# A change to a kernel

A Trainium2 kernel in raw Bass for eight cores. Each change is traced through the code before it is run; then its result is given, and at the end why.

## The inputs

From the reference program:

~~~python
kernel_name = 'mk_seq_postln_d1_jaxref_1024_450b25'
~~~

The reference program's inputs, by name, type and shape, before any split over the cores:

~~~text
L0_attn_input_tensor: float32 [8, 4096, 1024]
L0_attn_ln_gamma: float32 [1024]
L0_attn_ln_beta: float32 [1024]
L0_attn_W_in: float32 [1024, 4232]
L0_attn_b_in: float32 [4232]
L0_attn_A_log: float32 [8]
L0_attn_D_skip: float32 [8]
L0_attn_dt_bias: float32 [8]
L0_attn_W_out: float32 [2048, 1024]
L0_attn_b_out: float32 [1024]
L0_ffn_U1: float32 [1024, 256]
L0_ffn_V1: float32 [256, 4096]
L0_ffn_b1: float32 [4096]
L0_ffn_U2: float32 [4096, 256]
L0_ffn_V2: float32 [256, 1024]
L0_ffn_b2: float32 [1024]
~~~

## The kernel

This version passes the check below.

~~~python
import numpy as np
from contextlib import ExitStack
import concourse.bass as bass
import concourse.mybir as mybir
from concourse.bass import AP
from concourse.bass_utils import run_bass_kernel_spmd
F32 = mybir.dt.float32
I32 = mybir.dt.int32
AF = mybir.ActivationFunctionType
ALU = mybir.AluOpType
D = 1024
SEQ = 4096
HEADS = 8
T = 512
NT = SEQ // T
NC = 4
EPS = 1e-5
RING = 4
WZ, WX, WO, WU1, WVU, WV2 = 0, 8, 16, 24, 25, 33
def build_nc():
    nc = bass.Bass("TRN2", target_bir_lowering=False)
    ctx = ExitStack()
    def din(name, shape):
        return nc.dram_tensor(name, shape, F32, kind="ExternalInput")
    dx = din("x", [SEQ, D])
    dxf = din("xf", [8, 128, SEQ])
    dw = din("wst", [34, 128, 2048])
    dwbc = din("wbc", [128, 8, 128])
    dwdt = din("wdt", [128, 8, 8])
    dbz = din("bz", [128, 16])
    dbx = din("bx", [1, 2048])
    dbB = din("bB", [64, 1])
    dbC = din("bC", [64, 1])
    dbdt = din("bdt", [8, 1])
    ddtb = din("dtb", [8, 1])
    dbo = din("bo", [1, 1024])
    db1 = din("b1", [128, 32])
    db2 = din("b2", [1, 1024])
    dgam = din("gam", [128, 8])
    dbet = din("bet", [128, 8])
    dalog = din("alog", [8, 1])
    ddsk = din("dsk", [1, 8])
    dident = din("ident", [128, 128])
    dmask = din("mask", [128, 384])
    dones = din("onesc", [128, 256])
    dout = nc.dram_tensor("out", [SEQ, D], F32, kind="ExternalOutput")
    dscr = nc.dram_tensor("scr", [2, 8, T], F32, kind="Internal")
    def sb(name, *shape):
        return ctx.enter_context(nc.sbuf_tensor(name, list(shape), F32))
    uT = [sb("uT0", 128, 8, T), sb("uT1", 128, 8, T)]
    xst = [sb("xst0", 128, 1024), sb("xst1", 128, 1024)]
    r = sb("r", 128, NC, 1024)
    sz = [sb("sz0", 128, 4, T), sb("sz1", 128, 4, T)]
    xs = [sb("xs0", 128, NC, 512), sb("xs1", 128, NC, 512)]
    M = [sb("M0", 128, 2, 2, 384), sb("M1", 128, 2, 2, 384)]
    W = sb("W", 128, 2, 2, 384)
    abc = [sb("abc0", 128, 2, T), sb("abc1", 128, 2, T)]
    MV = [sb("MV0", 128, T), sb("MV1", 128, T)]
    el = [sb("el0", 128, 2), sb("el1", 128, 2)]
    Gm = sb("Gm", 128, 2, 384)
    DI = sb("DI", 128, 8, 128)
    hS = sb("hS", 128, 4, 256)
    ring = sb("ring", 128, RING, 2048)
    wbc = sb("wbcS", 128, 8, 128)
    wdt = sb("wdtS", 128, 8, 8)
    PT = sb("PT", 128, 2, T)
    Hs = [sb("Hs0", 128, T), sb("Hs1", 128, T)]
    bxb = sb("bxb", 128, 2048)
    bob = sb("bob", 128, 1024)
    b2b = sb("b2b", 128, 1024)
    BfT = sb("BfT", 64, T)
    C2 = sb("C2", 128, T)
    aT = sb("aT", 8, T)
    stk = sb("stk", 128, T)
    atm = sb("atm", 128, NC, 96)
    Btm = sb("Btm", 128, NC, 64)
    Bw = [sb("Bw0", 128, NC, 2, 64), sb("Bw1", 128, NC, 2, 64)]
    ident = sb("identS", 128, 128)
    mask = sb("maskS", 128, 384)
    ones = sb("onesS", 128, 256)
    bz = sb("bzS", 128, 16)
    b1 = sb("b1S", 128, 32)
    gam = sb("gamS", 128, 8)
    bet = sb("betS", 128, 8)
    bBs = sb("bBS", 64, 1)
    bCs = sb("bCS", 128, 1)
    bdt = sb("bdtS", 8, 1)
    dtb = sb("dtbS", 8, 1)
    Acol = sb("Acol", 8, 1)
    Dbc = sb("Dbc", 128, 8)
    bst = sb("bst", 128, NC, 2, 6)
    mv = sb("mv", 128, NC, 2)
    rs = sb("rs", 128, NC)
    nm = sb("nm", 128, NC)
    nv = sb("nv", 128, NC)
    nt = sb("nt", 128, NC)
    Wf = W[:].rearrange("p a b c -> p (a b c)")
    dtx, dtn, dtl = Wf[0:8, 0:512], Wf[0:8, 512:1024], Wf[0:8, 1024:1536]
    wT = dtl
    Rb, Mb = xst[0][:, 0:512], xst[0][:, 512:1024]
    QT = PT
    PS = ctx.enter_context(nc.psum_tensor("PS", [128, 4096], F32))
    def ps(bank, n=512, off=0, p0=0, pn=128):
        return PS[p0:p0 + pn, bank * 512 + off:bank * 512 + off + n]
    def sem(name):
        return ctx.enter_context(nc.semaphore(name))
    pe_lnb, pe_dt, pe_bc, pe_z, pe_atm, pe_btm, pe_g = (
        sem(n) for n in ("pe_lnb", "pe_dt", "pe_bc", "pe_z", "pe_atm", "pe_btm", "pe_g"))
    pe_t, pe_p, pe_h, pe_q, pe_f, pe_xs, pe_y, pe_hinc, pe_o = (
        sem(n) for n in ("pe_t", "pe_p", "pe_h", "pe_q", "pe_f", "pe_xs", "pe_y", "pe_hinc", "pe_o"))
    v_pro, v_st, v_dg, v_na, v_bc, v_a, v_stk, v_gb = (
        sem(n) for n in ("v_pro", "v_st", "v_dg", "v_na", "v_bc", "v_a", "v_stk", "v_gb"))
    v_x1T, v_e, v_mv, v_m, v_qt, v_xs, v_f, v_out, v_g, v_h, v_o, v_x1 = (
        sem(n) for n in ("v_x1T", "v_e", "v_mv", "v_m", "v_qt", "v_xs", "v_f", "v_out", "v_g", "v_h",
                         "v_o", "v_x1"))
    s_pro, s_l, s_w, s_z, s_e, s_mv, s_p, s_gelu, s_rm, s_uT = (
        sem(n) for n in ("s_pro", "s_l", "s_w", "s_z", "s_e", "s_mv", "s_p", "s_gelu", "s_rm", "s_uT"))
    g_bw, g_b2, g_u = (sem(n) for n in ("g_bw", "g_b2", "g_u"))
    d_res, d_out, d_scr, d_r, d_xf = (sem(n) for n in ("d_res", "d_out", "d_scr", "d_r", "d_xf"))
    d_xst = [sem("d_xst%d" % i) for i in range(2)]
    d_abc = [sem("d_abc%d" % i) for i in range(2)]
    d_w = [sem("d_w%d" % i) for i in range(RING)]
    n_res = 19
    stream = []
    for j in range(NT + 1):
        if j < NT:
            stream += [(WZ, pe_z, 16 * j + 2), (WZ + 1, pe_z, 16 * j + 4)]
        if j:
            stream += [(WU1, pe_p, 2 * j)]
            stream += [(WVU + g, pe_q, 32 * (j - 1) + 4 * g + 4) for g in range(8)]
            stream += [(WV2, pe_f, 4 * j)]
        if j < NT:
            stream += [(WX + i, pe_xs, 16 * j + 4) for i in range(2)]
            for q in range(1, 4):
                stream += [(WZ + 2 * q + i, pe_z, 16 * j + 4 * q + 2 * i + 2) for i in range(2)]
                stream += [(WX + 2 * q + i, pe_xs, 16 * j + 4 * q + 4) for i in range(2)]
                stream += [(WO + 2 * (q - 1) + i, pe_o, 16 * j + 4 * q) for i in range(2)]
            stream += [(WO + 6 + i, pe_o, 16 * j + 16) for i in range(2)]
    def sync_program(e):
        for dst, src in (
            (ident[:], dident.ap()), (ones[:], dones.ap()), (gam[:], dgam.ap()), (bet[:], dbet.ap()),
            (wdt[:], dwdt.ap()), (wbc[:], dwbc.ap()), (bz[:], dbz.ap()), (bBs[:], dbB.ap()),
            (bCs[0:64], dbC.ap()), (bCs[64:128], dbC.ap()), (bdt[:], dbdt.ap()), (dtb[:], ddtb.ap()),
            (Acol[:], dalog.ap()), (Dbc[:], AP(ddsk, 0, [[0, 128], [1, 8]])), (mask[:], dmask.ap()),
            (bxb[:], AP(dbx, 0, [[0, 128], [1, 2048]])), (bob[:], AP(dbo, 0, [[0, 128], [1, 1024]])),
            (b2b[:], AP(db2, 0, [[0, 128], [1, 1024]])), (b1[:], db1.ap()),
        ):
            e.dma_start(out=dst, in_=src).then_inc(d_res, 16)
        for n, (place, _, _) in enumerate(stream):
            if n >= RING:
                _, done, count = stream[n - RING]
                e.wait_ge(done, count)
            e.dma_start(out=ring[:, n % RING], in_=AP(dw, place * 128 * 2048, [[2048, 128], [1, 2048]])).then_inc(
                d_w[n % RING], 16)
        e.wait_ge(d_out, 16 * NC * NT)
    def tensor_program(e):
        taken = 0
        def slot():
            nonlocal taken
            n = taken
            taken += 1
            e.wait_ge(d_w[n % RING], 16 * (n // RING + 1))
            return ring[:, n % RING]
        def ln_broadcast(j):
            e.wait_ge(v_dg, j + 1)
            if j:
                e.wait_ge(v_h, 8 * (j - 1) + 2)
            e.matmul(ps(6), ones[:, 0:128], Wf[:, 0:512], start=True, stop=True)
            e.matmul(ps(7), ones[:, 0:128], Wf[:, 512:1024], start=True, stop=True).then_inc(pe_lnb, 1)
        def dt_and_bc(j):
            e.wait_ge(s_uT, 8 * j + 8)
            if j:
                e.wait_ge(v_h, 8 * j)
            for k in range(8):
                mm = e.matmul(ps(6, pn=8), wdt[:, k, :], uT[j % 2][:, k, :], start=(k == 0), stop=(k == 7))
            mm.then_inc(pe_dt, 1)
            for k in range(8):
                mm = e.matmul(ps(7), wbc[:, k, :], uT[j % 2][:, k, :], start=(k == 0), stop=(k == 7))
            mm.then_inc(pe_bc, 1)
        def z_group(j, q):
            for i in range(4):
                n = 16 * j + 4 * q + i
                if i % 2 == 0:
                    w = slot()
                if i >= 2:
                    e.wait_ge(s_z, n - 1)
                elif q == 0 and j:
                    e.wait_ge(v_o, 16 * (j - 1) + 15)
                elif q == 1 and j:
                    e.wait_ge(v_f, 4 * (j - 1) + 3)
                elif q == 1:
                    e.wait_ge(s_z, n - 1)
                elif q >= 2:
                    e.wait_ge(v_o, 16 * j + 4 * (q - 2) + 3)
                for k in range(8):
                    o = (i % 2) * 1024 + k * 128
                    mm = e.matmul(ps(i % 2), w[:, o:o + 128], uT[j % 2][:, k, :], start=(k == 0), stop=(k == 7))
                mm.then_inc(pe_z, 1)
        def chain(j):
            e.wait_ge(v_bc, j + 1)
            if j:
                e.wait_ge(v_g, 8 * j)
            for c in range(NC):
                mm = e.transpose(ps(4, 64, c * 64), BfT[:, c * 128:(c + 1) * 128], ident[0:64, 0:64])
            mm.then_inc(pe_btm, 1)
            for b in range(2):
                bank = 7 if b == 0 else 5
                s0, s1, te = b * 256, b * 256 + 128, b * 256 + 256
                e.matmul(ps(bank, 256), BfT[:, s0:s1], C2[0:64, s0:te], start=True, stop=True)
                mm = e.matmul(ps(bank, 128, 256), BfT[:, s1:te], C2[0:64, s1:te], start=True, stop=True)
            mm.then_inc(pe_g, 1)
            e.wait_ge(v_stk, j + 1)
            for c in range(NC):
                mm = e.transpose(ps(6, 96, c * 96), stk[0:96, c * 128:(c + 1) * 128], ident[0:96, 0:96])
            mm.then_inc(pe_atm, 1)
        def ffn(j):
            x1T = uT[j % 2]
            e.wait_ge(v_x1, 4 * j + 4)
            for f in range(8):
                if f >= 4:
                    e.wait_ge(v_x1T, 8 * j + f - 3)
                elif f < 2 and j + 1 < NT:
                    e.wait_ge(s_z, 16 * (j + 1) + 3 + f)
                for c in range(NC):
                    mm = e.transpose(ps(f % 4, 128, c * 128), r[:, c, f * 128:(f + 1) * 128], ident[:])
                mm.then_inc(pe_t, 1)
            w = slot()
            if j + 1 < NT:
                e.wait_ge(v_gb, j + 2)
            for mt in range(2):
                for k in range(8):
                    e.wait_ge(v_x1T, 8 * j + k + 1)
                    o = k * 256 + mt * 128
                    mm = e.matmul(ps(4 + mt), w[:, o:o + 128], x1T[:, k, :], start=(k == 0), stop=(k == 7))
                mm.then_inc(pe_p, 1)
            e.wait_ge(s_p, 2 * j + 2)
            ws = {}
            def hidden(m):
                if m % 4 == 0:
                    ws[m // 4] = slot()
                if m >= 4:
                    e.wait_ge(s_gelu, 32 * j + m - 3)
                for k in range(2):
                    o = (m % 4) * 256 + k * 128
                    mm = e.matmul(ps(m % 4), ws[m // 4][:, o:o + 128], PT[:, k, :], start=(k == 0), stop=(k == 1))
                mm.then_inc(pe_h, 1)
            def second(m):
                e.wait_ge(s_gelu, 32 * j + m + 1)
                for mt in range(2):
                    o = 1024 + (m % 4) * 256 + mt * 128
                    mm = e.matmul(ps(6 + mt), ws[m // 4][:, o:o + 128], Hs[m % 2][:], start=(m == 0), stop=(m == 31))
                mm.then_inc(pe_q, 1)
            hidden(0)
            for m in range(1, 32):
                hidden(m)
                second(m - 1)
            second(31)
        def ffn_out(j, w):
            e.wait_ge(v_qt, j + 1)
            for c in range(NC):
                if c >= 2:
                    e.wait_ge(v_f, 4 * j + c - 1)
                for n2 in range(2):
                    for k2 in range(2):
                        o = k2 * 1024 + n2 * 512
                        mm = e.matmul(ps((0 if c % 2 == 0 else 4) + n2), QT[:, k2, c * 128:(c + 1) * 128],
                                      w[:, o:o + 512], start=(k2 == 0), stop=(k2 == 1))
                mm.then_inc(pe_f, 1)
        def x_chunk(j, q, c, w):
            n = 16 * j + 4 * q + c
            if c >= 2:
                e.wait_ge(v_xs, n - 1)
            elif q == 1:
                e.wait_ge(v_xs, n - 1)
            elif q >= 2:
                e.wait_ge(v_o, 16 * j + 4 * (q - 2) + 4)
            for k in range(8):
                o = (k % 4) * 512
                mm = e.matmul(ps(2 + c % 2), uT[j % 2][:, k, c * 128:(c + 1) * 128], w[k // 4][:, o:o + 512],
                              start=(k == 0), stop=(k == 7))
            mm.then_inc(pe_xs, 1)
        def x_group(j, q):
            w = [slot(), slot()]
            for c in range(NC):
                x_chunk(j, q, c, w)
        def ssm(j, q, b):
            n = 8 * j + 2 * q + b
            X, m, ts = xs[q % 2], M[q % 2], slice(b * 256, (b + 1) * 256)
            e.wait_ge(v_xs, 16 * j + 4 * q + 2 * b + 2)
            e.wait_ge(v_m, n + 1)
            if n % 8:
                e.wait_ge(v_g, n)
            elif j:
                e.wait_ge(v_f, 4 * j)
            else:
                e.wait_ge(v_gb, 1)
            for hh in range(2):
                for pt in range(2):
                    pc = slice(hh * 256 + pt * 128, hh * 256 + (pt + 1) * 128)
                    e.matmul(ps(4 + hh, 256, pt * 256), X[:, 2 * b, pc], m[:, b, hh, 0:256],
                             start=(pt == 0), stop=False, skip_group_check=True)
                    e.matmul(ps(4 + hh, 128, pt * 256 + 128), X[:, 2 * b + 1, pc], m[:, b, hh, 256:384],
                             start=False, stop=False, skip_group_check=True)
            e.wait_ge(v_mv, 4 * j + q + 1)
            if n:
                e.wait_ge(v_h, n)
            for pt in range(2):
                for hh in range(2):
                    hp = slice(hh * 64, (hh + 1) * 64)
                    mm = e.matmul(ps(4 + hh, 256, pt * 256), hS[hp, q, pt * 128:(pt + 1) * 128], MV[q % 2][hp, ts],
                                  start=False, stop=True, skip_group_check=True)
            mm.then_inc(pe_y, 1)
            e.wait_ge(g_bw, 4 * j + q + 1)
            if q == 0 and b == 0 and j:
                e.wait_ge(v_qt, j)
            if q == 1 and b == 0 and j + 1 < NT:
                e.wait_ge(s_rm, j + 2)
            for s in range(2):
                for hh in range(2):
                    mm = e.matmul(ps(6, 256, 0, hh * 64, 64), Bw[q % 2][:, 2 * b + s, hh, :],
                                  X[:, 2 * b + s, hh * 256:(hh + 1) * 256], start=(s == 0), stop=(s == 1))
            mm.then_inc(pe_hinc, 1)
        def o_group(j, q):
            w = [slot(), slot()]
            for c in range(NC):
                n = 16 * j + 4 * q + c
                e.wait_ge(v_g, 8 * j + 2 * q + c // 2 + 1)
                if c >= 2:
                    e.wait_ge(v_o, n - 1)
                elif q == 3:
                    e.wait_ge(v_o, n - 1)
                elif c == 0:
                    e.wait_ge(s_z, 16 * j + 4 * (q + 1) + 4)
                else:
                    e.wait_ge(v_xs, 16 * j + 4 * (q + 1) + 4)
                for n2 in range(2):
                    for kk in range(4):
                        o = (kk % 2) * 1024 + n2 * 512
                        mm = e.matmul(ps(2 * (c % 2) + n2), sz[q % 2][:, kk, c * 128:(c + 1) * 128],
                                      w[kk // 2][:, o:o + 512], start=(kk == 0), stop=(kk == 3))
                mm.then_inc(pe_o, 1)
        e.wait_ge(d_res, 16 * n_res)
        ln_broadcast(0)
        for j in range(NT + 1):
            if j < NT:
                dt_and_bc(j)
                z_group(j, 0)
                chain(j)
            if j:
                ffn(j - 1)
                w2 = slot()
            if j < NT:
                w = [slot(), slot()]
                x_chunk(j, 0, 0, w)
                x_chunk(j, 0, 1, w)
            if j:
                ffn_out(j - 1, w2)
            if j < NT:
                x_chunk(j, 0, 2, w)
                x_chunk(j, 0, 3, w)
                z_group(j, 1)
                ssm(j, 0, 0)
                x_group(j, 1)
                ssm(j, 0, 1)
                o_group(j, 0)
                z_group(j, 2)
                if j + 1 < NT:
                    ln_broadcast(j + 1)
                ssm(j, 1, 0)
                x_group(j, 2)
                ssm(j, 1, 1)
                o_group(j, 1)
                z_group(j, 3)
                ssm(j, 2, 0)
                x_group(j, 3)
                ssm(j, 2, 1)
                ssm(j, 3, 0)
                o_group(j, 2)
                ssm(j, 3, 1)
                o_group(j, 3)
    def vector_program(e):
        e.wait_ge(d_res, 16 * n_res)
        e.memset(hS[:], 0.0)
        e.memset(stk[:], 0.0)
        for h in range(HEADS):
            e.tensor_scalar_mul(DI[:, h, :], ident[:], Dbc[:, h:h + 1])
        e.tensor_add(bdt[:], bdt[:], dtb[:])
        e.wait_ge(s_pro, 1)
        e.tensor_scalar_mul(Acol[:], Acol[:], -1.0)
        def rsqrt(cs):
            e.drain()
            e.tensor_scalar(nv[:, cs], mv[:, cs, 1], EPS, None, ALU.add)
            e.drain()
            e.tensor_scalar(rs[:, cs].bitcast(I32), nv[:, cs].bitcast(I32), -0.5, float(0x5F3759DF), ALU.mult, ALU.add)
            e.tensor_scalar_mul(nv[:, cs], nv[:, cs], -0.5)
            e.drain()
            for _ in range(4):
                e.tensor_tensor(nt[:, cs], rs[:, cs], rs[:, cs], ALU.mult)
                e.drain()
                e.tensor_tensor(nt[:, cs], nt[:, cs], nv[:, cs], ALU.mult)
                e.drain()
                e.scalar_tensor_tensor(rs[:, cs], nt[:, cs], 1.5, rs[:, cs], ALU.add, ALU.mult)
                e.drain()
        def moments(c, src):
            for i in range(2):
                e.bn_stats(bst[:, c, i, :], src[:, i * 512:(i + 1) * 512])
            e.drain()
            e.bn_aggr(mv[:, c, :], bst[:, c, :, :].rearrange("p a b -> p (a b)"))
            rsqrt(slice(c, c + 1))
        def normalise(c, done):
            e.drain()
            e.tensor_scalar(r[:, c, :], r[:, c, :], mv[:, c, 0:1], rs[:, c:c + 1],
                            ALU.subtract, ALU.mult).then_inc(done, 1)
        def ln1(j):
            for c in range(NC):
                e.wait_ge(d_xst[c % 2], 16 * (2 * j + c // 2 + 1))
                for i in range(2):
                    st = e.bn_stats(bst[:, c, i, :], xst[c % 2][:, i * 512:(i + 1) * 512])
                st.then_inc(v_st, 1)
            e.drain()
            for c in range(NC):
                e.bn_aggr(mv[:, c, :], bst[:, c, :, :].rearrange("p a b -> p (a b)"))
            rsqrt(slice(0, NC))
            e.scalar_tensor_tensor(nm[:], mv[:, :, 0], -1.0, rs[:], ALU.mult, ALU.mult)
            e.drain()
            for c in range(NC):
                e.tensor_scalar_mul(Wf[:, c * 128:(c + 1) * 128], ident[:], rs[:, c:c + 1])
            for c in range(NC):
                dg = e.tensor_scalar_mul(Wf[:, 512 + c * 128:512 + (c + 1) * 128], ident[:], nm[:, c:c + 1])
            dg.then_inc(v_dg, 1)
        def steps(j):
            e.wait_ge(pe_dt, j + 1)
            if j == 0:
                e.wait_ge(pe_lnb, 1)
            e.drain()
            e.tensor_scalar(dtx, ps(6, pn=8), bdt[:], None, ALU.add)
            e.drain()
            e.scalar_tensor_tensor(dtn, dtx, -1.0, dtx, ALU.mult, ALU.min).then_inc(v_na, 1)
            e.wait_ge(pe_bc, j + 1)
            e.tensor_scalar(BfT[:], ps(7, p0=0, pn=64), bBs[:], None, ALU.add)
            e.tensor_scalar(C2[64:128, :], ps(7, p0=64, pn=64), bCs[64:128], None, ALU.add)
            e.tensor_scalar(C2[0:64, :], ps(7, p0=64, pn=64), bCs[64:128], None, ALU.add).then_inc(v_bc, 1)
            e.wait_ge(s_l, j + 1)
            e.scalar_tensor_tensor(stk[0:8, :], dtx, 0.0, dtl, ALU.max, ALU.add)
            e.drain()
            e.tensor_scalar(dtn, stk[0:8, :], Acol[:], None, ALU.mult)
            e.drain()
            if j:
                e.wait_ge(d_scr, 16 * j)
            for b in range(2):
                bs = slice(b * 256, (b + 1) * 256)
                sc = e.tensor_tensor_scan(aT[:, bs], dtn[:, bs], ones[0:8], 0.0, ALU.add, ALU.mult)
            sc.then_inc(v_a, 1)
            e.drain()
            e.tensor_copy(stk[32:40, :], aT[:])
            e.wait_ge(s_w, j + 1)
            e.tensor_tensor(stk[64:72, :], wT, stk[0:8, :], ALU.mult).then_inc(v_stk, 1)
        def columns(j):
            e.wait_ge(pe_btm, j + 1)
            if j:
                e.wait_ge(g_bw, 4 * j)
            e.tensor_copy(Btm[:], ps(4, 256).rearrange("p (a b) -> p a b", a=NC))
            e.wait_ge(pe_g, j + 1)
            e.tensor_tensor(Gm[:, 0, :], ps(7, 384), mask[:], ALU.mult)
            e.tensor_tensor(Gm[:, 1, :], ps(5, 384), mask[:], ALU.mult)
            e.wait_ge(pe_atm, j + 1)
            e.tensor_copy(atm[:], ps(6, 384).rearrange("p (a b) -> p a b", a=NC))
            e.drain().then_inc(v_gb, 1)
        def masks(j, q):
            n = 4 * j + q
            m = M[q % 2]
            e.wait_ge(d_abc[q % 2], 16 * (n // 2 + 1))
            if n >= 2:
                e.wait_ge(pe_y, 2 * n - 2)
            for b in range(2):
                for hh in range(2):
                    h, t0 = 2 * q + hh, b * 256
                    e.tensor_scalar(m[:, b, hh, 0:256], abc[q % 2][:, hh, t0:t0 + 256],
                                    atm[:, 2 * b, 32 + h:33 + h], 0.0, ALU.subtract, ALU.min)
                    dif = e.tensor_scalar(m[:, b, hh, 256:384], abc[q % 2][:, hh, t0 + 128:t0 + 256],
                                          atm[:, 2 * b + 1, 32 + h:33 + h], 0.0, ALU.subtract, ALU.min)
            dif.then_inc(v_e, 1)
            if q == 2 and j + 1 < NT:
                e.wait_ge(pe_lnb, j + 2)
            for b in range(2):
                for hh in range(2):
                    h = 2 * q + hh
                    d0, d1 = atm[:, 2 * b, h:h + 1], atm[:, 2 * b + 1, h:h + 1]
                    e.scalar_tensor_tensor(W[:, b, hh, 0:128], Gm[:, b, 0:128], d0, DI[:, h, :], ALU.mult, ALU.add)
                    e.tensor_scalar_mul(W[:, b, hh, 128:256], Gm[:, b, 128:256], d0)
                    e.scalar_tensor_tensor(W[:, b, hh, 256:384], Gm[:, b, 256:384], d1, DI[:, h, :],
                                           ALU.mult, ALU.add)
            e.wait_ge(s_mv, n + 1)
            e.tensor_copy(el[q % 2][:], MV[q % 2][:, 255:512:256])
            e.drain()
            e.tensor_tensor(MV[q % 2][:], MV[q % 2][:], C2[:], ALU.mult).then_inc(v_mv, 1)
            e.drain()
            e.wait_ge(s_e, n + 1)
            for b in range(2):
                e.tensor_tensor(m[:, b], m[:, b], W[:, b], ALU.mult).then_inc(v_m, 1)
        def xs_out(j, q, c):
            n = 16 * j + 4 * q + c
            e.wait_ge(pe_xs, n + 1)
            if c == 0 and 4 * j + q >= 2:
                e.wait_ge(pe_hinc, 2 * (4 * j + q) - 2)
            e.tensor_tensor(xs[q % 2][:, c, :], ps(2 + c % 2), bxb[:, q * 512:(q + 1) * 512],
                            ALU.add).then_inc(v_xs, 1)
        def gate(j, q, b):
            n = 8 * j + 2 * q + b
            ts = slice(b * 256, (b + 1) * 256)
            e.wait_ge(pe_y, n + 1)
            e.wait_ge(s_z, 16 * j + 4 * q + 4)
            e.tensor_tensor(sz[q % 2][:, :, ts], PS[:, 2048:3072].rearrange("p (a b) -> p a b", a=4),
                            sz[q % 2][:, :, ts], ALU.mult).then_inc(v_g, 1)
            e.wait_ge(pe_hinc, n + 1)
            e.scalar_tensor_tensor(hS[:, q, :], hS[:, q, :], el[q % 2][:, b:b + 1], ps(6, 256),
                                   ALU.mult, ALU.add).then_inc(v_h, 1)
        def residual(j):
            e.wait_ge(d_r, 16 * (j + 1))
            for c in range(NC):
                e.scalar_tensor_tensor(r[:, c, :], r[:, c, :], 2.0, bob[:], ALU.mult, ALU.add)
            e.drain()
        def o_out(j, q, c):
            e.wait_ge(pe_o, 16 * j + 4 * q + c + 1)
            e.tensor_tensor(r[:, c, :], PS[:, 2 * (c % 2) * 512:2 * (c % 2) * 512 + 1024], r[:, c, :],
                            ALU.add).then_inc(v_o, 1)
        ln1(0)
        for j in range(NT + 1):
            if j < NT:
                steps(j)
                columns(j)
            if j:
                for f in range(8):
                    e.wait_ge(pe_t, 8 * (j - 1) + f + 1)
                    e.tensor_copy(uT[(j - 1) % 2][:, f, :], ps(f % 4)).then_inc(v_x1T, 1)
            if j < NT:
                masks(j, 0)
            if j:
                e.wait_ge(pe_q, 32 * j)
                e.tensor_copy(QT[:, 0, :], ps(6))
                e.tensor_copy(QT[:, 1, :], ps(7))
                e.drain().then_inc(v_qt, 1)
            if j < NT:
                xs_out(j, 0, 0)
                xs_out(j, 0, 1)
            if j:
                for c in range(NC):
                    e.wait_ge(pe_f, 4 * (j - 1) + c + 1)
                    e.wait_ge(g_b2, 4 * (j - 1) + c + 1)
                    b0 = 0 if c % 2 == 0 else 2048
                    e.tensor_tensor(r[:, c, :], PS[:, b0:b0 + 1024], r[:, c, :], ALU.add).then_inc(v_f, 1)
                    e.drain()
                    moments(c, r[:, c, :])
                    normalise(c, v_out)
            if j < NT:
                xs_out(j, 0, 2)
                xs_out(j, 0, 3)
                gate(j, 0, 0)
                masks(j, 1)
                for c in range(NC):
                    xs_out(j, 1, c)
                gate(j, 0, 1)
                residual(j)
                for c in range(NC):
                    o_out(j, 0, c)
                if j + 1 < NT:
                    ln1(j + 1)
                gate(j, 1, 0)
                masks(j, 2)
                for c in range(NC):
                    xs_out(j, 2, c)
                gate(j, 1, 1)
                e.drain()
                for c in range(NC):
                    o_out(j, 1, c)
                gate(j, 2, 0)
                masks(j, 3)
                for c in range(NC):
                    xs_out(j, 3, c)
                gate(j, 2, 1)
                gate(j, 3, 0)
                e.drain()
                for c in range(NC):
                    o_out(j, 2, c)
                gate(j, 3, 1)
                e.drain()
                for c in range(NC):
                    o_out(j, 3, c)
                    e.drain()
                    moments(c, r[:, c, :])
                    normalise(c, v_x1)
    def scalar_program(e):
        def ln_copies(j):
            e.wait_ge(pe_lnb, j + 1)
            e.activation(Rb, ps(6), AF.Identity)
            e.activation(Mb, ps(7), AF.Identity).then_inc(s_rm, 1)
        def affine(j):
            for f in range(8):
                e.wait_ge(g_u, 8 * j + f + 1)
                e.activation(uT[j % 2][:, f, :], uT[j % 2][:, f, :], AF.Identity, scale=gam[:, f:f + 1],
                             bias=bet[:, f:f + 1]).then_inc(s_uT, 1)
        def silu(j, q):
            for i in range(4):
                ft = 4 * q + i
                e.wait_ge(pe_z, 16 * j + ft + 1)
                e.activation(sz[q % 2][:, i, :], ps(i % 2), AF.Silu, bias=bz[:, ft:ft + 1]).then_inc(s_z, 1)
        def exps(j, q):
            n = 4 * j + q
            e.wait_ge(d_abc[q % 2], 16 * (n // 2 + 1))
            if n >= 2:
                e.wait_ge(pe_y, 2 * n - 2)
            for hh in range(2):
                hp = slice(hh * 64, (hh + 1) * 64)
                mvx = e.activation(MV[q % 2][hp, :], abc[q % 2][hp, hh, :], AF.Exp)
            mvx.then_inc(s_mv, 1)
            e.wait_ge(v_e, n + 1)
            mf = M[q % 2][:].rearrange("p a b c -> p (a b c)")
            e.activation(mf, mf, AF.Exp).then_inc(s_e, 1)
        e.wait_ge(d_res, 16 * n_res)
        e.activation(Acol[:], Acol[:], AF.Exp).then_inc(s_pro, 1)
        ln_copies(0)
        affine(0)
        for j in range(NT + 1):
            if j < NT:
                e.wait_ge(v_na, j + 1)
                e.activation(dtl, dtn, AF.Exp)
                e.drain()
                e.activation(dtl, dtl, AF.Ln, bias=ones[0:8, 0:1]).then_inc(s_l, 1)
                e.wait_ge(v_a, j + 1)
                for b in range(2):
                    bs = slice(b * 256, (b + 1) * 256)
                    wx = e.activation(wT[:, bs], aT[:, bs], AF.Exp, scale=-1.0,
                                      bias=aT[:, b * 256 + 255:b * 256 + 256])
                wx.then_inc(s_w, 1)
                silu(j, 0)
                exps(j, 0)
            if j:
                for mt in range(2):
                    e.wait_ge(pe_p, 2 * (j - 1) + mt + 1)
                    e.activation(PT[:, mt, :], ps(4 + mt), AF.Identity).then_inc(s_p, 1)
                for m in range(32):
                    n = 32 * (j - 1) + m
                    e.wait_ge(pe_h, n + 1)
                    if n >= 2:
                        e.wait_ge(pe_q, n - 1)
                    e.activation(Hs[m % 2][:], ps(m % 4), AF.Gelu_apprx_tanh, bias=b1[:, m:m + 1]).then_inc(s_gelu, 1)
            if j < NT:
                silu(j, 1)
                exps(j, 1)
                silu(j, 2)
                if j + 1 < NT:
                    ln_copies(j + 1)
                exps(j, 2)
                silu(j, 3)
                exps(j, 3)
                if j + 1 < NT:
                    affine(j + 1)
    def gpsimd_program(e):
        def load_rows(j, c):
            if c < 2 and j:
                e.wait_ge(v_st, 4 * (j - 1) + c + 3)
                e.wait_ge(g_u, 8 * j)
            elif c >= 2:
                e.wait_ge(v_st, 4 * j + c - 1)
            e.dma_start(out=xst[c % 2][:], in_=AP(dx, (j * T + c * 128) * D, [[D, 128], [1, D]])).then_inc(
                d_xst[c % 2], 16)
        def load_features(j):
            if j >= 2:
                e.wait_ge(pe_p, 2 * (j - 1))
            e.dma_start(out=uT[j % 2][:], in_=AP(dxf, j * T, [[SEQ, 128], [128 * SEQ, 8], [1, T]])).then_inc(d_xf, 16)
        def scaled(j):
            e.wait_ge(s_rm, j + 1)
            e.wait_ge(d_xf, 16 * (j + 1))
            u = uT[j % 2]
            for f in range(8):
                e.tensor_tensor(u[:, f, :], u[:, f, :], Rb, ALU.mult)
            e.drain()
            for f in range(8):
                e.tensor_tensor(u[:, f, :], u[:, f, :], Mb, ALU.add).then_inc(g_u, 1)
        def spread(j, q):
            n = 4 * j + q
            if n >= 2:
                e.wait_ge(v_e, n - 1)
                e.wait_ge(s_mv, n - 1)
            e.dma_start(out=abc[q % 2][:], in_=AP(dscr, (j % 2) * 8 * T + 2 * q * T, [[0, 128], [T, 2], [1, T]])).then_inc(
                d_abc[q % 2], 16)
        def weighted_b(j, q):
            n = 4 * j + q
            if q == 0:
                e.wait_ge(v_gb, j + 1)
            if n >= 2:
                e.wait_ge(pe_hinc, 2 * n - 2)
            for c in range(NC):
                for hh in range(2):
                    h = 64 + 2 * q + hh
                    bw = e.tensor_scalar(Bw[q % 2][:, c, hh, :], Btm[:, c, :], atm[:, c, h:h + 1], None, ALU.mult)
            bw.then_inc(g_bw, 1)
        for c in range(2):
            load_rows(0, c)
        load_features(0)
        for c in range(2, 4):
            load_rows(0, c)
        scaled(0)
        for j in range(NT + 1):
            if j < NT:
                e.wait_ge(v_a, j + 1)
                e.dma_start(out=dscr.ap()[j % 2], in_=aT[:]).then_inc(d_scr, 16)
                e.wait_ge(d_scr, 16 * (j + 1))
                spread(j, 0)
                spread(j, 1)
                weighted_b(j, 0)
            if j:
                e.wait_ge(pe_t, 8 * j)
                for c in range(NC):
                    e.tensor_tensor(r[:, c, :], r[:, c, :], b2b[:], ALU.add).then_inc(g_b2, 1)
            if j + 1 < NT:
                load_features(j + 1)
            if j < NT:
                weighted_b(j, 1)
            if j:
                for c in range(NC):
                    e.wait_ge(v_out, 4 * (j - 1) + c + 1)
                    e.dma_start(out=AP(dout, ((j - 1) * T + c * 128) * D, [[D, 128], [1, D]]),
                                in_=r[:, c, :]).then_inc(d_out, 16)
            if j < NT:
                if j:
                    e.wait_ge(d_out, 16 * NC * j)
                e.dma_start(out=r[:], in_=AP(dx, j * T * D, [[D, 128], [128 * D, NC], [1, D]])).then_inc(d_r, 16)
                if j + 1 < NT:
                    load_rows(j + 1, 0)
                    load_rows(j + 1, 1)
                spread(j, 2)
                weighted_b(j, 2)
                if j + 1 < NT:
                    load_rows(j + 1, 2)
                    load_rows(j + 1, 3)
                spread(j, 3)
                if j + 1 < NT:
                    scaled(j + 1)
                weighted_b(j, 3)
    with nc.Block("mamba_ffn", no_gpsimd_drain=True) as B:
        B.tensor(tensor_program)
        B.vector(vector_program)
        B.scalar(scalar_program)
        B.sync(sync_program)
        B.gpsimd(gpsimd_program)
    ctx.close()
    return nc
def _prep_shared(L0_attn_W_in, L0_attn_b_in, L0_attn_A_log, L0_attn_D_skip,
                 L0_attn_dt_bias, L0_attn_W_out, L0_attn_b_out, L0_attn_ln_gamma,
                 L0_attn_ln_beta, L0_ffn_U1, L0_ffn_V1, L0_ffn_b1, L0_ffn_U2,
                 L0_ffn_V2, L0_ffn_b2):
    f = lambda a: np.asarray(a, np.float32)
    c = np.ascontiguousarray
    W, b = f(L0_attn_W_in), f(L0_attn_b_in)
    m = {}
    wz = W[:, 0:2048].reshape(8, 128, 8, 2, 128).transpose(2, 1, 3, 0, 4).reshape(8, 128, 2048)
    wx = W[:, 2048:4096].reshape(2, 4, 128, 4, 512).transpose(3, 0, 2, 1, 4).reshape(8, 128, 2048)
    wo = f(L0_attn_W_out).reshape(8, 2, 128, 1024).transpose(0, 2, 1, 3).reshape(8, 128, 2048)
    u1 = f(L0_ffn_U1).reshape(8, 128, 256).transpose(1, 0, 2).reshape(1, 128, 2048)
    v1 = f(L0_ffn_V1).reshape(2, 128, 8, 4, 128).transpose(2, 1, 3, 0, 4).reshape(8, 128, 1024)
    u2 = f(L0_ffn_U2).reshape(8, 4, 128, 256).transpose(0, 2, 1, 3).reshape(8, 128, 1024)
    v2 = f(L0_ffn_V2).reshape(2, 128, 1024).transpose(1, 0, 2).reshape(1, 128, 2048)
    m["wst"] = c(np.concatenate([wz, wx, wo, u1, np.concatenate([v1, u2], axis=2), v2], axis=0))
    m["wbc"] = c(W[:, 4096:4224].reshape(8, 128, 128).transpose(1, 0, 2))
    m["wdt"] = c(W[:, 4224:4232].reshape(8, 128, 8).transpose(1, 0, 2))
    m["bz"] = c(b[0:2048].reshape(16, 128).T)
    m["bx"] = c(b[2048:4096].reshape(1, 2048))
    m["bB"] = c(b[4096:4160].reshape(64, 1))
    m["bC"] = c(b[4160:4224].reshape(64, 1))
    m["bdt"] = c(b[4224:4232].reshape(8, 1))
    m["dtb"] = c(f(L0_attn_dt_bias).reshape(8, 1))
    m["bo"] = c(f(L0_attn_b_out).reshape(1, 1024))
    m["b1"] = c(f(L0_ffn_b1).reshape(32, 128).T)
    m["b2"] = c(f(L0_ffn_b2).reshape(1, 1024))
    m["gam"] = c(f(L0_attn_ln_gamma).reshape(8, 128).T)
    m["bet"] = c(f(L0_attn_ln_beta).reshape(8, 128).T)
    m["alog"] = c(f(L0_attn_A_log).reshape(8, 1))
    m["dsk"] = c(f(L0_attn_D_skip).reshape(1, 8))
    m["ident"] = np.eye(128, dtype=np.float32)
    tri = np.triu(np.ones((128, 128), np.float32))
    m["mask"] = c(np.concatenate([tri, np.ones((128, 128), np.float32), tri], axis=1))
    m["onesc"] = np.ones((128, 256), np.float32)
    return m
def kernel(L0_attn_input_tensor, L0_attn_ln_gamma, L0_attn_ln_beta, L0_attn_W_in,
           L0_attn_b_in, L0_attn_A_log, L0_attn_D_skip, L0_attn_dt_bias,
           L0_attn_W_out, L0_attn_b_out, L0_ffn_U1, L0_ffn_V1, L0_ffn_b1,
           L0_ffn_U2, L0_ffn_V2, L0_ffn_b2):
    x = np.ascontiguousarray(np.asarray(L0_attn_input_tensor, np.float32))
    shared = _prep_shared(L0_attn_W_in, L0_attn_b_in, L0_attn_A_log,
                          L0_attn_D_skip, L0_attn_dt_bias, L0_attn_W_out,
                          L0_attn_b_out, L0_attn_ln_gamma, L0_attn_ln_beta,
                          L0_ffn_U1, L0_ffn_V1, L0_ffn_b1, L0_ffn_U2,
                          L0_ffn_V2, L0_ffn_b2)
    nc = build_nc()
    in_maps = []
    for i in range(8):
        im = dict(shared)
        im["x"] = np.ascontiguousarray(x[i])
        im["xf"] = np.ascontiguousarray(x[i].T).reshape(8, 128, SEQ)
        in_maps.append(im)
    res = run_bass_kernel_spmd(nc, in_maps, core_ids=list(range(8)))
    out = np.stack([np.asarray(r["out"], np.float32) for r in res.results])
    return out
~~~

## The check

Each version is built for the chip and then run in the instruction-level simulator with its race detector on. The run must end, and the outputs must be finite and agree with the reference within bounds. A version can fail by a data race, a semaphore race, a deadlock, NaN or inf, wrong values, a read of memory that it has not written, or a refusal by the build. The simulator fills memory that was never written with NaN and refuses most reads of bytes that still belong to an earlier tile. The race detector takes semaphore waits and drains, with what follows from them, as order. Queue order serves between TensorE's matmuls and transposes, except in the row-tile case below; on another engine it does not order a compute instruction's write after an earlier compute instruction's read, whatever the distance. It also counts as data races, when nothing orders them, two engines on one PSUM bank and 32-partition quadrant, reads included; two matmuls from different row tiles of one tiling mode into one bank and quadrant; and two Pool instructions in which different Q7 cores both read or both write the same 16 partitions, the cores being counted from each operand's start partition. A wait on an engine's compute instruction covers its earlier compute instructions. Most reads of SBUF or PSUM bytes last written under another tensor's name are refused, padding included.

## Change 1, to the kernel above

~~~diff
--- before.py
+++ after.py
@@ -108,6 +108,7 @@
         sem(n) for n in ("pe_lnb", "pe_dt", "pe_bc", "pe_z", "pe_atm", "pe_btm", "pe_g"))
     pe_t, pe_p, pe_h, pe_q, pe_f, pe_xs, pe_y, pe_hinc, pe_o = (
         sem(n) for n in ("pe_t", "pe_p", "pe_h", "pe_q", "pe_f", "pe_xs", "pe_y", "pe_hinc", "pe_o"))
+    v_u = sem("v_u")
     v_pro, v_st, v_dg, v_na, v_bc, v_a, v_stk, v_gb = (
         sem(n) for n in ("v_pro", "v_st", "v_dg", "v_na", "v_bc", "v_a", "v_stk", "v_gb"))
     v_x1T, v_e, v_mv, v_m, v_qt, v_xs, v_f, v_out, v_g, v_h, v_o, v_x1 = (
@@ -120,7 +121,9 @@
     d_xst = [sem("d_xst%d" % i) for i in range(2)]
     d_abc = [sem("d_abc%d" % i) for i in range(2)]
     d_w = [sem("d_w%d" % i) for i in range(RING)]
-    n_res = 19
+    d_late, d_xf0 = sem("d_late"), sem("d_xf0")
+    d_row = [sem("d_row%d" % i) for i in range(NC)]
+    n_res, n_late = 12, 6
     stream = []
     for j in range(NT + 1):
         if j < NT:
@@ -139,14 +142,18 @@
     def sync_program(e):
         for dst, src in (
             (ident[:], dident.ap()), (ones[:], dones.ap()), (gam[:], dgam.ap()), (bet[:], dbet.ap()),
-            (wdt[:], dwdt.ap()), (wbc[:], dwbc.ap()), (bz[:], dbz.ap()), (bBs[:], dbB.ap()),
-            (bCs[0:64], dbC.ap()), (bCs[64:128], dbC.ap()), (bdt[:], dbdt.ap()), (dtb[:], ddtb.ap()),
-            (Acol[:], dalog.ap()), (Dbc[:], AP(ddsk, 0, [[0, 128], [1, 8]])), (mask[:], dmask.ap()),
-            (bxb[:], AP(dbx, 0, [[0, 128], [1, 2048]])), (bob[:], AP(dbo, 0, [[0, 128], [1, 1024]])),
-            (b2b[:], AP(db2, 0, [[0, 128], [1, 1024]])), (b1[:], db1.ap()),
+            (wdt[:], dwdt.ap()), (wbc[:], dwbc.ap()), (bdt[:], dbdt.ap()), (dtb[:], ddtb.ap()),
+            (Acol[:], dalog.ap()), (bBs[:], dbB.ap()), (bCs[64:128], dbC.ap()), (bz[:], dbz.ap()),
         ):
             e.dma_start(out=dst, in_=src).then_inc(d_res, 16)
         for n, (place, _, _) in enumerate(stream):
+            if n == RING:
+                for dst, src in (
+                    (mask[:], dmask.ap()), (Dbc[:], AP(ddsk, 0, [[0, 128], [1, 8]])),
+                    (bxb[:], AP(dbx, 0, [[0, 128], [1, 2048]])), (bob[:], AP(dbo, 0, [[0, 128], [1, 1024]])),
+                    (b2b[:], AP(db2, 0, [[0, 128], [1, 1024]])), (b1[:], db1.ap()),
+                ):
+                    e.dma_start(out=dst, in_=src).then_inc(d_late, 16)
             if n >= RING:
                 _, done, count = stream[n - RING]
                 e.wait_ge(done, count)
@@ -379,14 +386,8 @@
                 ssm(j, 3, 1)
                 o_group(j, 3)
     def vector_program(e):
-        e.wait_ge(d_res, 16 * n_res)
         e.memset(hS[:], 0.0)
         e.memset(stk[:], 0.0)
-        for h in range(HEADS):
-            e.tensor_scalar_mul(DI[:, h, :], ident[:], Dbc[:, h:h + 1])
-        e.tensor_add(bdt[:], bdt[:], dtb[:])
-        e.wait_ge(s_pro, 1)
-        e.tensor_scalar_mul(Acol[:], Acol[:], -1.0)
         def rsqrt(cs):
             e.drain()
             e.tensor_scalar(nv[:, cs], mv[:, cs, 1], EPS, None, ALU.add)
@@ -413,16 +414,24 @@
                             ALU.subtract, ALU.mult).then_inc(done, 1)
         def ln1(j):
             for c in range(NC):
-                e.wait_ge(d_xst[c % 2], 16 * (2 * j + c // 2 + 1))
+                if j:
+                    e.wait_ge(d_xst[c % 2], 16 * (2 * (j - 1) + c // 2 + 1))
+                    rows = xst[c % 2][:]
+                else:
+                    e.wait_ge(d_row[c], 16)
+                    rows = r[:, c, :]
                 for i in range(2):
-                    st = e.bn_stats(bst[:, c, i, :], xst[c % 2][:, i * 512:(i + 1) * 512])
-                st.then_inc(v_st, 1)
+                    st = e.bn_stats(bst[:, c, i, :], rows[:, i * 512:(i + 1) * 512])
+                if j:
+                    st.then_inc(v_st, 1)
             e.drain()
             for c in range(NC):
                 e.bn_aggr(mv[:, c, :], bst[:, c, :, :].rearrange("p a b -> p (a b)"))
             rsqrt(slice(0, NC))
             e.scalar_tensor_tensor(nm[:], mv[:, :, 0], -1.0, rs[:], ALU.mult, ALU.mult)
             e.drain()
+            if j == 0:
+                e.wait_ge(d_res, 16 * n_res)
             for c in range(NC):
                 e.tensor_scalar_mul(Wf[:, c * 128:(c + 1) * 128], ident[:], rs[:, c:c + 1])
             for c in range(NC):
@@ -456,6 +465,8 @@
             e.wait_ge(s_w, j + 1)
             e.tensor_tensor(stk[64:72, :], wT, stk[0:8, :], ALU.mult).then_inc(v_stk, 1)
         def columns(j):
+            if j == 0:
+                e.wait_ge(d_late, 16 * n_late)
             e.wait_ge(pe_btm, j + 1)
             if j:
                 e.wait_ge(g_bw, 4 * j)
@@ -465,6 +476,9 @@
             e.tensor_tensor(Gm[:, 1, :], ps(5, 384), mask[:], ALU.mult)
             e.wait_ge(pe_atm, j + 1)
             e.tensor_copy(atm[:], ps(6, 384).rearrange("p (a b) -> p a b", a=NC))
+            if j == 0:
+                for h in range(HEADS):
+                    e.tensor_scalar_mul(DI[:, h, :], ident[:], Dbc[:, h:h + 1])
             e.drain().then_inc(v_gb, 1)
         def masks(j, q):
             n = 4 * j + q
@@ -516,7 +530,8 @@
             e.scalar_tensor_tensor(hS[:, q, :], hS[:, q, :], el[q % 2][:, b:b + 1], ps(6, 256),
                                    ALU.mult, ALU.add).then_inc(v_h, 1)
         def residual(j):
-            e.wait_ge(d_r, 16 * (j + 1))
+            if j:
+                e.wait_ge(d_r, 16 * j)
             for c in range(NC):
                 e.scalar_tensor_tensor(r[:, c, :], r[:, c, :], 2.0, bob[:], ALU.mult, ALU.add)
             e.drain()
@@ -525,6 +540,15 @@
             e.tensor_tensor(r[:, c, :], PS[:, 2 * (c % 2) * 512:2 * (c % 2) * 512 + 1024], r[:, c, :],
                             ALU.add).then_inc(v_o, 1)
         ln1(0)
+        e.tensor_add(bdt[:], bdt[:], dtb[:])
+        e.wait_ge(s_pro, 1)
+        e.tensor_scalar_mul(Acol[:], Acol[:], -1.0)
+        e.wait_ge(s_rm, 1)
+        e.wait_ge(d_xf0, 16)
+        for f in range(4, 8):
+            e.tensor_tensor(uT[0][:, f, :], uT[0][:, f, :], Rb, ALU.mult)
+            e.drain()
+            e.tensor_tensor(uT[0][:, f, :], uT[0][:, f, :], Mb, ALU.add).then_inc(v_u, 1)
         for j in range(NT + 1):
             if j < NT:
                 steps(j)
@@ -595,8 +619,11 @@
             e.activation(Rb, ps(6), AF.Identity)
             e.activation(Mb, ps(7), AF.Identity).then_inc(s_rm, 1)
         def affine(j):
-            for f in range(8):
-                e.wait_ge(g_u, 8 * j + f + 1)
+            for f in ((4, 0, 5, 6, 1, 7, 2, 3) if j == 0 else range(8)):
+                if j == 0 and f >= 4:
+                    e.wait_ge(v_u, f - 3)
+                else:
+                    e.wait_ge(g_u, max(8 * j - 4, 0) + f + 1)
                 e.activation(uT[j % 2][:, f, :], uT[j % 2][:, f, :], AF.Identity, scale=gam[:, f:f + 1],
                              bias=bet[:, f:f + 1]).then_inc(s_uT, 1)
         def silu(j, q):
@@ -616,6 +643,7 @@
             e.wait_ge(v_e, n + 1)
             mf = M[q % 2][:].rearrange("p a b c -> p (a b c)")
             e.activation(mf, mf, AF.Exp).then_inc(s_e, 1)
+        e.dma_start(out=uT[0][:], in_=AP(dxf, 0, [[SEQ, 128], [128 * SEQ, 8], [1, T]])).then_inc(d_xf0, 16)
         e.wait_ge(d_res, 16 * n_res)
         e.activation(Acol[:], Acol[:], AF.Exp).then_inc(s_pro, 1)
         ln_copies(0)
@@ -657,11 +685,15 @@
                     affine(j + 1)
     def gpsimd_program(e):
         def load_rows(j, c):
-            if c < 2 and j:
-                e.wait_ge(v_st, 4 * (j - 1) + c + 3)
-                e.wait_ge(g_u, 8 * j)
+            if c < 2:
+                if j > 1:
+                    e.wait_ge(v_st, 4 * (j - 2) + c + 3)
+                    e.wait_ge(g_u, 8 * (j - 1) + 4)
+                else:
+                    e.wait_ge(g_u, 4)
+                    e.wait_ge(v_u, 4)
             elif c >= 2:
-                e.wait_ge(v_st, 4 * j + c - 1)
+                e.wait_ge(v_st, 4 * (j - 1) + c - 1)
             e.dma_start(out=xst[c % 2][:], in_=AP(dx, (j * T + c * 128) * D, [[D, 128], [1, D]])).then_inc(
                 d_xst[c % 2], 16)
         def load_features(j):
@@ -670,12 +702,15 @@
             e.dma_start(out=uT[j % 2][:], in_=AP(dxf, j * T, [[SEQ, 128], [128 * SEQ, 8], [1, T]])).then_inc(d_xf, 16)
         def scaled(j):
             e.wait_ge(s_rm, j + 1)
-            e.wait_ge(d_xf, 16 * (j + 1))
+            if j:
+                e.wait_ge(d_xf, 16 * j)
+            else:
+                e.wait_ge(d_xf0, 16)
             u = uT[j % 2]
-            for f in range(8):
+            for f in range(8 if j else 4):
                 e.tensor_tensor(u[:, f, :], u[:, f, :], Rb, ALU.mult)
             e.drain()
-            for f in range(8):
+            for f in range(8 if j else 4):
                 e.tensor_tensor(u[:, f, :], u[:, f, :], Mb, ALU.add).then_inc(g_u, 1)
         def spread(j, q):
             n = 4 * j + q
@@ -695,11 +730,8 @@
                     h = 64 + 2 * q + hh
                     bw = e.tensor_scalar(Bw[q % 2][:, c, hh, :], Btm[:, c, :], atm[:, c, h:h + 1], None, ALU.mult)
             bw.then_inc(g_bw, 1)
-        for c in range(2):
-            load_rows(0, c)
-        load_features(0)
-        for c in range(2, 4):
-            load_rows(0, c)
+        for c in range(NC):
+            e.dma_start(out=r[:, c, :], in_=AP(dx, c * 128 * D, [[D, 128], [1, D]])).then_inc(d_row[c], 16)
         scaled(0)
         for j in range(NT + 1):
             if j < NT:
@@ -725,7 +757,7 @@
             if j < NT:
                 if j:
                     e.wait_ge(d_out, 16 * NC * j)
-                e.dma_start(out=r[:], in_=AP(dx, j * T * D, [[D, 128], [128 * D, NC], [1, D]])).then_inc(d_r, 16)
+                    e.dma_start(out=r[:], in_=AP(dx, j * T * D, [[D, 128], [128 * D, NC], [1, D]])).then_inc(d_r, 16)
                 if j + 1 < NT:
                     load_rows(j + 1, 0)
                     load_rows(j + 1, 1)
~~~

### Trace

1. The hunks in order.
- New semaphore `v_u`.
- New `d_late`, `d_xf0`, `d_row[0..3]`; `n_res` goes from 19 to 12, `n_late` is 6.
- `sync_program`: 12 loads on `d_res`; at stream index 4, six loads on `d_late` (`mask`, `Dbc`, `bxb`, `bob`, `b2b`, `b1`); `bCs[0:64]` is no longer loaded.
- Vector start: the `d_res` wait, the `DI` products, the `bdt` add and the `Acol` negation leave the top.
- `ln1`: j=0 reads `r` under `d_row`, j>0 reads `xst` with counts shifted by one block; `v_st` only for j>0; `d_res` wait before the diagonals.
- `columns`: `d_late` wait and the `DI` products at j=0.
- `residual`: `d_r` shifted.
- After `ln1(0)`: `bdt`, `Acol`, then `uT[0]` features 4..7 scaled on Vector, raising `v_u`.
- Scalar: `affine` order and counts; a DMA of `uT[0]` on `d_xf0`.
- GpSimd: `load_rows`, `scaled`, first loads into `r`, the loop's `r` load only for j>0.

2. Load counts. The first list holds ident, ones, gam, bet, wdt, wbc, bdt, dtb, Acol, bBs, bCs[64:128], bz: 12, so `16 * n_res` = 192 is the full sum. The late list holds 6, so 96 is the full sum. The Trainium skill's DMA page says that only the full count means the data landed; both waits take the full sum, so no partial count is trusted.

3. Is `bCs[0:64]` read anywhere? Both C2 lines in `steps` use `bCs[64:128]` as scalar. No other line reads `bCs`. The dropped load has no reader.

4. Can the late loads be stuck? They are issued at `n == RING`, before `e.wait_ge(done, count)` of index 4, and indices 0..3 wait on nothing. Vector's `e.wait_ge(d_late, 16 * n_late)` therefore depends on no compute.

5. Late readers. `mask` and `Dbc` are read in `columns(0)` after the wait. `bxb` (`xs_out`) and `bob` (`residual`) are later on Vector. `b2b` is read by GpSimd first at j=1, after `e.wait_ge(pe_t, 8 * j)`; those transposes wait `v_x1` >= 4, raised by Vector after `d_late`. `b1` is read by Scalar after `pe_h`, whose matmul also follows `v_x1`. All are ordered by chains of waits.

6. Early readers. Tensor and Scalar keep their `d_res` waits. Vector's first use of a resident load is `ident` in the `ln1(0)` diagonals, behind `if j == 0: e.wait_ge(d_res, ...)`. Before it, `ln1(0)` touches only `r`, `bst`, `mv`, `rs`, `nv`, `nt`, `nm`, and the memsets touch `hS` and `stk`. The `bdt` add follows. `Acol` is negated after `s_pro` >= 1, so after Scalar's Exp. `steps(0)` opens with a drain before `bdt` is read, and more drains precede the read of `Acol`.

7. Is `DI` ready for `masks(0, 0)`? The eight products sit before `e.drain().then_inc(v_gb, 1)` in `columns(0)`, and `masks` is later on the same engine. The drain orders write before read. `DI` has no reader on another engine.

8. First block's statistics. GpSimd sends four DMAs into `r[:, c, :]`, each on its own `d_row[c]`; Vector waits 16 on each before `bn_stats`. The two 512-wide slices of `rows` cover 1024. All four rows are waited for, so `residual(0)` needs no `d_r`. Its in-place write follows `bn_stats` reads; the drains of `ln1(0)` and `steps` lie between, so the write after read is ordered by more than the queue. No one else touches `r` at j=0 before `residual(0)`.

9. Later `r` loads. At j=1 GpSimd waits `d_out` >= 64 and then loads, taking `d_r` to 16; `residual(1)` waits 16. At j=4 both are 64, at j=7 both are 112. j=8 loads nothing and has no residual. The counts match.

10. Features of block 0. Scalar issues the `uT[0]` DMA as its first instruction; out is [128, 8, 512] and the source pattern [128][8][512]. ACT is an HWDGE issuer in the Trainium skill's DMA page, and there is no cast. It is the first write of `uT[0]`. GpSimd waits `d_xf0` >= 16 in `scaled(0)`, Vector waits it before f=4. `Rb` and `Mb` come from `ln_copies(0)`, and both engines wait `s_rm` >= 1; one increment there covers the earlier `Rb` copy.

11. Vector against GpSimd on `uT[0]`: features 4..7 and 0..3 are disjoint bytes. Within Vector, multiply, drain, add closes the read after write. Within GpSimd all multiplies, drain, then adds, every operand starting at partition 0, so each core stays on its own partitions. The Trainium skill's SBUF page describes a port lock between these engines, which costs time only.

12. `affine(0)` order 4, 0, 5, 6, 1, 7, 2, 3: `v_u` targets are 1, 2, 3, 4 for f = 4, 5, 6, 7; `g_u` targets are f+1 = 1, 2, 3, 4 for f = 0..3. Each target is the add for that very feature. `s_uT` still reaches 8, which `dt_and_bc(0)` waits for. For j=1 the targets are 4+f+1 = 5..12, since `scaled(0)` gives 4 and `scaled(1)` gives 8. For j=7 they are 53..60; the total is 4+56 = 60.

13. Could the start form a cycle? Vector: `d_row`, `d_res`, `v_dg`; Tensor: `ln_broadcast(0)` gives `pe_lnb`; Scalar: `s_pro` first, then `s_rm`; Vector waits `s_pro`, then `s_rm`, then `d_xf0` and raises `v_u`; GpSimd raises `g_u`; Scalar raises `s_uT`; Tensor raises `pe_dt`, on which `steps(0)` waits. Each link points back to something already issued, so no cycle closes.

14. PSUM banks 6 and 7 at the start: Scalar reads them in `ln_copies(0)`, and the next matmuls there wait `s_uT` >= 8, later on Scalar. Vector's new block reads no PSUM. No bank pair meets.

15. `xst` reuse, the riskiest place, since `Rb`/`Mb` are in `xst[0]` and now have two readers. `load_rows(1, 0)` waits `g_u` >= 4 and `v_u` >= 4. The fourth add on each engine follows every multiply and add that reads them there, and a wait on an engine's compute instruction covers its earlier compute instructions. Scalar's writes precede through `s_rm`. `xst[1]` is untouched before `load_rows(1, 1)`.

16. `v_st` counts: `ln1(1)` raises 1..4. `load_rows(1, 2)` waits 1 and `(1, 3)` waits 2, the reads of rows 0 and 1. `load_rows(2, 0)` waits 3 and `g_u` >= 12, `(2, 1)` waits 4. `load_rows(7, 0)` waits 23 and `g_u` >= 52; `ln1(6)` brings `v_st` to 24 and `scaled(6)` brings `g_u` to 52. `d_xst` targets for j=1 are 16, 16, 32, 32, for j=7 up to 224, equal to two loads per buffer per block. Is one buffer ever loaded twice in flight? The second load waits on statistics that waited for the first.

17. `ln_copies(1)` overwrites `xst[0]`: it follows `pe_lnb` >= 2, hence `v_dg` >= 2, hence Vector's `d_xst` waits and reads of both loads. Closed.

18. `load_features(1)` is now the first on `d_xf`: 16, and `scaled(1)` waits 16; `scaled(7)` waits 112 after seven loads. `load_features(2)` rewrites `uT[0]` after `pe_p` >= 2, which lies behind block 0's matmuls and the new scaling.

19. Weighing. No tensor was added, so space is unchanged, and seven semaphores bring the count to about 70 of the 256 on the core, of which some are reserved. Every shifted count agrees at the first, middle or last trip. The riskiest new access is Vector's read of `Rb`/`Mb` against the reload of `xst[0]`, closed by `e.wait_ge(v_u, 4)`. The forecast is a pass.

Verdict before the run: it passes the check (chance of passing: 93 in 100).

### Result

The version passed the check. It also gave the right result on a Trainium2 chip.

## Why change 1 passed

A near version failed with a semaphore race:

~~~text
SemaphoreRace: DVE (I-7839) waits for semaphore $153 d_r >= 16, which can be met by Pool (I-15104) (incremented it to 16) and also by Pool (I-15107) (incremented it to 64): on hardware the wait may pass after either.
~~~

From that version to this one:

~~~diff
--- before.py
+++ after.py
@@ -122,5 +122,6 @@
     d_abc = [sem("d_abc%d" % i) for i in range(2)]
     d_w = [sem("d_w%d" % i) for i in range(RING)]
-    d_late = sem("d_late")
+    d_late, d_xf0 = sem("d_late"), sem("d_xf0")
+    d_row = [sem("d_row%d" % i) for i in range(NC)]
     n_res, n_late = 12, 6
     stream = []
@@ -418,5 +419,5 @@
                     rows = xst[c % 2][:]
                 else:
-                    e.wait_ge(d_r, 16 * (c + 1))
+                    e.wait_ge(d_row[c], 16)
                     rows = r[:, c, :]
                 for i in range(2):
@@ -530,5 +531,6 @@
                                    ALU.mult, ALU.add).then_inc(v_h, 1)
         def residual(j):
-            e.wait_ge(d_r, 16 * (j + NC))
+            if j:
+                e.wait_ge(d_r, 16 * j)
             for c in range(NC):
                 e.scalar_tensor_tensor(r[:, c, :], r[:, c, :], 2.0, bob[:], ALU.mult, ALU.add)
@@ -543,5 +545,5 @@
         e.tensor_scalar_mul(Acol[:], Acol[:], -1.0)
         e.wait_ge(s_rm, 1)
-        e.wait_ge(d_xf, 16)
+        e.wait_ge(d_xf0, 16)
         for f in range(4, 8):
             e.tensor_tensor(uT[0][:, f, :], uT[0][:, f, :], Rb, ALU.mult)
@@ -642,5 +644,5 @@
             mf = M[q % 2][:].rearrange("p a b c -> p (a b c)")
             e.activation(mf, mf, AF.Exp).then_inc(s_e, 1)
-        e.dma_start(out=uT[0][:], in_=AP(dxf, 0, [[SEQ, 128], [128 * SEQ, 8], [1, T]])).then_inc(d_xf, 16)
+        e.dma_start(out=uT[0][:], in_=AP(dxf, 0, [[SEQ, 128], [128 * SEQ, 8], [1, T]])).then_inc(d_xf0, 16)
         e.wait_ge(d_res, 16 * n_res)
         e.activation(Acol[:], Acol[:], AF.Exp).then_inc(s_pro, 1)
@@ -701,5 +703,8 @@
         def scaled(j):
             e.wait_ge(s_rm, j + 1)
-            e.wait_ge(d_xf, 16 * (j + 1))
+            if j:
+                e.wait_ge(d_xf, 16 * j)
+            else:
+                e.wait_ge(d_xf0, 16)
             u = uT[j % 2]
             for f in range(8 if j else 4):
@@ -727,5 +732,5 @@
             bw.then_inc(g_bw, 1)
         for c in range(NC):
-            e.dma_start(out=r[:, c, :], in_=AP(dx, c * 128 * D, [[D, 128], [1, D]])).then_inc(d_r, 16)
+            e.dma_start(out=r[:, c, :], in_=AP(dx, c * 128 * D, [[D, 128], [1, D]])).then_inc(d_row[c], 16)
         scaled(0)
         for j in range(NT + 1):
~~~

The easiest place to break was the first block's four row loads, all issued back to back by GpSimd into `r[:, c, :]` and in flight together. Each now raises its own semaphore, `.then_inc(d_row[c], 16)`, and `ln1(0)` waits `e.wait_ge(d_row[c], 16)`. Only one DMA ever adds to each, so one increment can meet each wait.

The near version put all four on `d_r` and waited `16 * (c + 1)`. Its message says Vector's wait for `d_r >= 16` can be met by Pool (I-15104), counted to 16, and also by Pool (I-15107), counted to 64. The four row loads are the first to raise `d_r`, by 16 each, so these two are the first and the last of them. The count therefore did not tell which row had landed.

The deciding rule is in the message and in the Trainium skill's DMA page: DMAs finish independently, and two in flight on one semaphore can fill each other's count, so each in-flight slot needs its own semaphore where a wait counts only some of them.

With the row loads off `d_r`, only the block loads for j>0 raise it. Each follows `e.wait_ge(d_out, 16 * NC * j)`. Those stores come after `residual(j - 1)`, which for j>1 has already waited for the previous load (at j=1 there is none on `d_r`), so `e.wait_ge(d_r, 16 * j)` has one possible source.

The trace in hindsight. The forecast was right. Step 8 decided it: four loads, "each on its own `d_row[c]`", each waited at 16; step 9 closed the remaining `d_r` loads at 16, 64 and 112. Step 19 ranked the `xst[0]` reload as the riskiest access; the near version's failure was instead at the row loads, which step 8 had already closed. The pass settles, for the checker, the shifted `v_st`, `g_u`, `d_xst` and `d_xf` counts of steps 12, 16 and 18; the chip run gave right values too. No step rests on left-out lines.

To carry over. When a change splits one load into several DMAs issued without waits between them, check that each has its own semaphore wherever a consumer waits for one of them before all have landed. Then recount the waits left on the old semaphore.
